# Inverse height transform (p4): 64-row split over bank pairs, with new PSUM bank rotation, waits and bias-matmul placement

A Trainium2 kernel in raw Bass, reviewed for correctness before it was run.

## The reference

~~~python
import numpy as np
import jax
import jax.numpy as jnp
def _softmax(x, axis=-1):
    return jax.nn.softmax(x, axis=axis)
def _gelu(x):
    return jax.nn.gelu(x, approximate=True)
def _silu(x):
    return jax.nn.silu(x)
def _sigmoid(x):
    return jax.nn.sigmoid(x)
def _layernorm(x, axis=-1, eps=1e-05):
    m = jnp.mean(x, axis=axis, keepdims=True)
    v = jnp.var(x, axis=axis, keepdims=True)
    return (x - m) / jnp.sqrt(v + eps)
def _scatter_add(tgt, idx, src, axis=0):
    return tgt.at[idx].add(src)
def _segment_sum(src, seg, n):
    return jax.ops.segment_sum(src, seg, n)
kernel_name = 'mk_conv_preact_d1_conv_nhwc768_r2_8650c2'
def setup_inputs(seed: int=0):
    np.random.seed(seed)
    _w = jnp.asarray
    def _rec_inputs():
        import jax
        import jax.numpy as jnp
        _gk = jax.random.key(seed)
        x = -0.0002221 + 1 * jax.random.normal(jax.random.fold_in(_gk, 1), (8, 32, 32, 384), jnp.float32)
        return x
    x = _rec_inputs()
    def _L0_conv_setup():
        import jax, jax.numpy as jnp
        import numpy as np
        DIM = 384
        NUM_BLOCKS = 4
        BLOCK = DIM // NUM_BLOCKS
        SCALE = 0.02
        def _block_mul(t, w):
            return jnp.einsum('...bd,bdk->...bk', t, w)
        key = jax.random.key(seed)
        ks = jax.random.split(key, 7)
        x = jax.random.normal(ks[0], (8, 32, 32, DIM), dtype=jnp.float32)
        w1 = SCALE * jax.random.normal(ks[1], (2, NUM_BLOCKS, BLOCK, BLOCK), dtype=jnp.float32)
        b1 = SCALE * jax.random.normal(ks[2], (2, NUM_BLOCKS, BLOCK), dtype=jnp.float32)
        w2 = SCALE * jax.random.normal(ks[3], (2, NUM_BLOCKS, BLOCK, BLOCK), dtype=jnp.float32)
        b2 = SCALE * jax.random.normal(ks[4], (2, NUM_BLOCKS, BLOCK), dtype=jnp.float32)
        lim = 1.0 / np.sqrt(DIM)
        bias_w = jax.random.uniform(ks[5], (DIM, DIM), minval=-lim, maxval=lim, dtype=jnp.float32)
        bias_b = jax.random.uniform(ks[6], (DIM,), minval=-lim, maxval=lim, dtype=jnp.float32)
        return {'x': x, 'w1': w1, 'b1': b1, 'w2': w2, 'b2': b2, 'bias_w': bias_w, 'bias_b': bias_b}
    _L0_conv_all = _L0_conv_setup()
    _L0_conv_in = {k: v for k, v in _L0_conv_all.items() if k in ('w1', 'b1', 'w2', 'b2', 'bias_w', 'bias_b')}
    del _L0_conv_all
    return {'x': x, 'L0_conv_w1': _L0_conv_in['w1'], 'L0_conv_b1': _L0_conv_in['b1'], 'L0_conv_w2': _L0_conv_in['w2'], 'L0_conv_b2': _L0_conv_in['b2'], 'L0_conv_bias_w': _L0_conv_in['bias_w'], 'L0_conv_bias_b': _L0_conv_in['bias_b']}
def reference(x, L0_conv_w1, L0_conv_b1, L0_conv_w2, L0_conv_b2, L0_conv_bias_w, L0_conv_bias_b):
    import jax
    import jax.numpy as jnp
    def _L0_conv_ref(x, w1, b1, w2, b2, bias_w, bias_b):
        import jax, jax.numpy as jnp
        import numpy as np
        DIM = 384
        NUM_BLOCKS = 4
        BLOCK = DIM // NUM_BLOCKS
        SCALE = 0.02
        def _block_mul(t, w):
            return jnp.einsum('...bd,bdk->...bk', t, w)
        B, H, W, C = x.shape
        nb = w1.shape[1]
        bs = C // nb
        bias = x @ bias_w.T + bias_b
        xb = x.reshape(B, H, W, nb, bs)
        xf = jnp.fft.rfftn(xb, axes=(1, 2), norm='ortho')
        xr, xi = (xf.real, xf.imag)
        r1 = jax.nn.relu(_block_mul(xr, w1[0]) - _block_mul(xi, w1[1]) + b1[0])
        i1 = jax.nn.relu(_block_mul(xr, w1[1]) + _block_mul(xi, w1[0]) + b1[1])
        r2 = _block_mul(r1, w2[0]) - _block_mul(i1, w2[1]) + b2[0]
        i2 = _block_mul(r2, w2[1]) + _block_mul(i1, w2[0]) + b2[1]
        xc = jax.lax.complex(r2, i2)
        out = jnp.fft.irfftn(xc, s=(H, W), axes=(1, 2), norm='ortho')
        out = out.reshape(B, H, W, C)
        return out + bias
    def _gn(v, G=32, eps=1e-05):
        B_, H_, W_, C_ = v.shape
        g = v.reshape(B_, H_, W_, G, C_ // G)
        m = jnp.mean(g, axis=(1, 2, 4), keepdims=True)
        s = jnp.var(g, axis=(1, 2, 4), keepdims=True)
        return ((g - m) / jnp.sqrt(s + eps)).reshape(v.shape)
    def _ln_c(v, eps=1e-06):
        m = jnp.mean(v, axis=-1, keepdims=True)
        s = jnp.var(v, axis=-1, keepdims=True)
        return (v - m) / jnp.sqrt(s + eps)
    def _ln_t(v, eps=1e-05):
        m = jnp.mean(v, axis=-1, keepdims=True)
        s = jnp.var(v, axis=-1, keepdims=True)
        return (v - m) / jnp.sqrt(s + eps)
    def _to_tokens(v):
        B_, H_, W_, C_ = v.shape
        return v.reshape(B_, H_ * W_, C_)
    def _from_tokens(t, like):
        return t.reshape(like.shape)
    x = x + _L0_conv_ref(_gn(x), L0_conv_w1, L0_conv_b1, L0_conv_w2, L0_conv_b2, L0_conv_bias_w, L0_conv_bias_b)
    return x
_drawn_inputs = setup_inputs
def setup_inputs(seed=0):
    import zlib
    import numpy as np
    out = dict(_drawn_inputs(seed))
    spreads = {}
    factors = {'L0_conv_b1': 8.0}
    for name, (base, spread) in spreads.items():
        noise = np.random.default_rng([zlib.crc32(name.encode()), seed]).standard_normal(out[name].shape)
        drawn = base * np.exp(spread * noise) if base else spread * noise
        out[name] = jnp.asarray(drawn.astype(out[name].dtype))
    for name, factor in factors.items():
        out[name] = (out[name] * factor).astype(out[name].dtype)
    return out
~~~

## The kernel before

This version passed the check below.

Parts that the change does not touch are left out, as marked.

~~~python
import numpy as np
import concourse.bass as bass
from concourse import mybir
from contextlib import ExitStack
BATCHES, SIDE, CH = 8, 32, 384
BLOCKS, BC = 4, 96
GROUP = 12
TILES = 8
NT = 3
KT = NT + 1
PIX = SIDE * SIDE
GN_EPS = 1e-5
LOAD_PIECES = ((0, 0, 96, 0, 0, 0), (0, 96, 128, 0, 1, 0), (1, 0, 64, 0, 1, 32), (1, 64, 128, 1, 0, 0), (2, 0, 32, 1, 0, 64), (2, 32, 128, 1, 1, 0))
WIDE_PIECES = ((0, 0, 64, 0, 0, 0), (1, 0, 64, 0, 1, 32), (1, 64, 128, 1, 0, 0), (2, 64, 128, 1, 1, 32))
SMALL_PIECES = ((0, 64, 96, 0, 0, 64), (0, 96, 128, 0, 1, 0), (2, 0, 32, 1, 0, 64), (2, 32, 64, 1, 1, 0))
ROOT = float(np.sqrt(SIDE))
def by_unit(a):
    a = np.moveaxis(a, -3, -1)
    return np.stack([a[..., 0, :, :, :], np.roll(a[..., 1, :, :, :], 1, axis=-3)], axis=-4)
def fourier_tables():
    w = np.arange(SIDE)
    width = np.zeros((2, 4, SIDE, 2, 2, 2, 16))
# ... lines 23 to 105 left out
Y_SCALE = 64.0
H_SCALE = 32.0
Z_EVAC = 2.0 ** -7
H_EVAC = 1 / H_SCALE
G_EVAC = 2.0 ** -12
W_TOP = 8.0
TAB, TAB16 = {}, {}
TABW = TAB16W = 0
# ... lines 114 to 156 left out
def spectral_block_kernel(nc, x, w1, b1, b1h, w2, w2t, b2, bias_wt, bias_b, tab_d, tab16_d, marks_d, out):
# ... lines 158 to 160 left out
    ALU = mybir.AluOpType
    ACT = mybir.ActivationFunctionType
    AX = mybir.AxisListType
    ctx = ExitStack()
    with ctx:
        def sb(name, shape, dt=f32):
            return ctx.enter_context(nc.sbuf_tensor(name, shape, dt))
        def sem(name):
            return ctx.enter_context(nc.semaphore(name))
# ... lines 170 to 177 left out
        g = sb("g", [128, 2, TILES, CH], f16)
        o_sb = sb("o_sb", [128, TILES, CH])
        tab = sb("tab", [128, TABW])
        tab16 = sb("tab16", [128, 2, TAB16W], f16)
# ... lines 182 to 210 left out
        b2row0 = sb("b2row0", [BC, BLOCKS, 128])
        bias_all = sb("bias_all", [128, CH])
        added = sb("added", [128, 2, CH])
        unscale = sb("unscale", [128, 1])
        def view(buf, at, rows, *dims):
            n = int(np.prod(dims))
            names = "abcd"[:len(dims)]
            flat = buf[0:rows, at:at + n]
            return flat.rearrange(f"k ({' '.join(names)}) -> k {' '.join(names)}", **dict(zip(names, dims)))
        o_words = o_sb[:, :, :].rearrange("k t c -> k (t c)")
        g_words = g[:, :, :, :].rearrange("k s t c -> k (s t c)").bitcast(f32)
        w1raw = view(o_words, 0, 128, BLOCKS, 2, BC)
        biasraw = view(o_words, 768, 128, 3, CH)
        w2raw = view(o_words, 1920, 128, 2, 3, BC)
        w2real = view(o_words, 2496, 128, 2, 3, BC)
        w2f = view(g_words, 0, 128, 2, 2, 4 * BC)
        w2T = view(g_words, 1536, BC, BLOCKS, 2, BC)
        w2imag = view(g_words, 2304, BC, BLOCKS, BC)
        psum = ctx.enter_context(nc.psum_tensor("bank", [128, 8, 512], f32))
        banks = [psum[:, i, :] for i in range(8)]
        y_bank = banks[0:2]
        b_bank = banks[2:5]
        c_bank = banks[5:8]
        def rho_bank(j, more):
            return ((*b_bank[0:2], *y_bank, b_bank[2]) if more else (*b_bank, *c_bank[0:2]))[j % 5]
        def spec_bank(u):
            return (*c_bank, y_bank[0], *b_bank[0:2], *c_bank)[u]
        p1_bank = (y_bank[1], b_bank[2])
        EARLY = 3
        o_bank = [*b_bank, y_bank[1]]
        def g_bank(gi, more):
            return y_bank[gi] if gi < 2 and not more else c_bank[gi % 3]
        x_loaded = [[sem(f"x_loaded{p}{h}") for h in range(2)] for p in range(2)]
        width_in = sem("width_in")
        consts_in = sem("consts_in")
        tables_in = sem("tables_in")
        w1_in = sem("w1_in")
        b1_in = sem("b1_in")
        w2_in = sem("w2_in")
        bias_in = sem("bias_in")
        shift_in = sem("shift_in")
        added_ready = sem("added_ready")
        shift_prod = sem("shift_prod")
        x_shifted = sem("x_shifted")
        y3_ready = sem("y3_ready")
        stored = [sem(f"stored{h}") for h in range(2)]
        w1_zeroed = sem("w1_zeroed")
        zeroed = sem("zeroed")
        w1r_ready = sem("w1r_ready")
# ... lines 260 to 271 left out
        y_prod = sem("y_prod")
        y_raw = sem("y_raw")
        y_sq = sem("y_sq")
        dve_step = sem("dve_step")
# ... lines 276 to 281 left out
        spec_prod = sem("spec_prod")
        spec_sum = sem("spec_sum")
        rh_ready, rl_ready = sem("rh_ready"), sem("rl_ready")
        rho_prod, rhoh_ready, rhol_ready = sem("rho_prod"), sem("rhoh_ready"), sem("rhol_ready")
        g_prod, gh_ready, gl_ready = sem("g_prod"), sem("gh_ready"), sem("gl_ready")
        o_prod = sem("o_prod")
        o_ready = sem("o_ready")
        SHORT_UNITS = (3, 7)
        Y_ITEMS = 2 * NT
        MEANS, MOMENTS, VAR_READ, CENTRED = 4, 15, 16, 23
        NSTEP = 23
        def T(name, rows=128):
            if name in TAB:
                return tab[0:rows, TAB[name][0]:TAB[name][1]]
            return tab16[0:rows, :, TAB16[name][0]:TAB16[name][1]]
        width = T("width").rearrange("k (a m) -> k a m", a=2)
        height = T("height").rearrange("k s (a m) -> k s a m", a=2)
        heightT = T("heightT").rearrange("k s (a m) -> k s a m", a=2)
        xf, xi = T("xf"), T("xi")
        inv, inv_low = (T(name).rearrange("k s (a m) -> k s a m", a=2) for name in ("inv", "inv_low"))
# ... lines 302 to 316 left out
        def w2_loads():
            for tile, first, last, k, ri, ch in LOAD_PIECES:
                of = w2[ri].rearrange("(p k) c n -> k c p n", k=2)[k][ch:ch + last - first]
                yield w2raw[first:last, :, tile, :], of
                if ri:
                    of = w2[0].rearrange("(p k) c n -> k c p n", k=2)[k][ch:ch + last - first]
                    yield w2real[first:last, :, tile, :], of
            for ri in range(2):
                yield w2T[:, :, ri, :], w2t[ri].rearrange("b k n -> k b n")
            yield w2imag[:, :, :], w2[1].rearrange("b k n -> k b n")
        def shift_loads():
            yield b2rows[:, :], b2.rearrange("a b n -> a (b n)")
            yield b2col[:, :], b2[0].rearrange("b n -> n b")
            yield bias_all[:, :], bias_b.rearrange("(o n) -> o n", o=1).to_broadcast([128, CH])
        def bias_loads():
            for q in range(3):
                yield biasraw[q:128:4, :, :], bias_wt[0:288, :].rearrange("(b i q) n -> q i b n", q=3, b=3)[q]
            yield biasraw[3:128:4, :, :], bias_wt[288:384, :].rearrange("(i b) n -> i b n", b=3)
        N_W1, N_B1, N_W2, N_BIAS, N_SHIFT = (len(list(loads())) for loads in (w1_loads, b1_loads, w2_loads, bias_loads, shift_loads))
        N_ZERO = 6
        WIDTH_COLS = TAB["width"][1]
        def place(part, t):
            return (t + part) % 4
        def rho_columns(s, j):
            return rho[:, s, j // 3, j % 3, :, 16:76]
        def rho_sums(bank):
            return bank.rearrange("k (t m) -> k t m", t=TILES)[:, :, 0:60]
        def rho_third(s, half, at):
            return rho[:, s, half, :, :, at:at + 12].rearrange("k b t m -> k (b t) m")
        def full_units(ct):
            one = yraw[:, ct, 0, 0:384]
            return bass.AP(one.tensor, one.offset, [one.ap[0], [640, 2], one.ap[1]])
        def block_columns(bank, blk):
            if blk < 3:
                return bank[:, 0:3 * BC].rearrange("p (q c i) -> p q c i", q=3, c=3)[:, :, blk, :]
            return bank[:, 3 * BC:CH]
        def rho_x(s, half, bank):
            pairs = [(rho[:, s, half, :, :, at:at + 4].rearrange("k a t m -> k (a t) m"), bank[:, of:of + 96].rearrange("k (t m) -> k t m", m=4))
                     for of, at in ((0, 12), (128, 76))]
            return pairs + [(rhoX[:, s, half, :, 12:14], bank[:, 256:352].rearrange("k (a c) -> k a c", a=3)[:, :, 0:2])]
        w1_parts = ([w1R[:, s, :, :, :].rearrange("k b a n -> k (b a n)") for s in range(2)], w1raw.rearrange("k b a n -> k (b a n)"), s1[:, :])
        bias_parts = ([biasw[:, s, :, :].rearrange("k b (q p) -> k b q p", q=4) for s in range(2)], biasraw.rearrange("k b (p q) -> k b q p", q=4), sbias[:, :])
        w2_parts = ([w2s[:, s, :, :, :, :].rearrange("k p a c n -> k (p a c n)") for s in range(2)],
                    w2f.rearrange("k p a n -> k (p a n)"), s2[:, :])
        def w2_form(first_row, last_row, part, slot):
            return w2f[first_row:last_row, :, part, BC * slot:BC * slot + BC].rearrange("k b (q i) -> k b i q", q=3)
        def w2_product(tile):
            bank, at = ((c_bank[0], 0), (c_bank[0], 2 * BC), (c_bank[1], 0))[tile]
            return bank[:, at:at + 2 * BC].rearrange("k (p n) -> k p n", p=2)
        def by_group(v):
            return v.rearrange("k b (i q) -> k b i q", q=3)
        block = ctx.enter_context(nc.Block())
        @block.sync
        def _(sp):
# ... lines 371 to 391 left out
            with nc.allow_non_contiguous_dma(reason="one column of 96 per block"):
                for dst, src in shift_loads():
                    sp.dma_start(dst, src).then_inc(shift_in, 16)
            def store(b, tiles=TILES // 2):
                for t in range(0, TILES, tiles):
                    sp.wait_ge(o_ready, 8 * b + 8 + t + tiles)
                    sp.dma_start(out[b, :, t * CH:(t + tiles) * CH],
# ... lines 399 to 413 left out
            for h in range(2):
                sp.wait_ge(stored[h], 16 * BATCHES + 16 * TILES // 2)
        @block.tensor
        def _(pe):
            def mm(o, lhsT, rhs, start, stop, **kw):
                return nc.tensor.matmul(o, lhsT, rhs, start=start, stop=stop, **kw)
            def p1(b, p, m, first=False):
                h, ct = m // NT, m % NT
                if m >= 2 or not first:
                    pe.wait_ge(y_raw, Y_ITEMS * b + m - 1)
                if m == 0 and not first:
                    pe.wait_ge(o_ready, 8 * b)
# ... lines 426 to 430 left out
                for i in range(4):
                    t = 4 * h + i
                    src = x_sb[p][:, t, 128 * ct:128 * ct + 128]
                    last = mm(p1_bank[m % 2][:, 128 * i:128 * i + 128], src, width[:, 0 if t == 0 else 1, :], True, True)
                last.then_inc(y_prod, 1)
            def group_mean(src, at):
                mm(y_bank[0][:, at:at + NT], own, src[:, 0:NT], True, False)
                return mm(y_bank[0][:, at:at + NT], block3, src[:, NT:NT + 1].to_broadcast([128, NT]), False, True)
            def mean(b):
                pe.wait_ge(y_raw, Y_ITEMS * (b + 1))
                pe.wait_ge(dve_step, NSTEP * b + MEANS)
                group_mean(mc, 0).then_inc(mean_prod, 1)
            def variance(b):
                pe.wait_ge(dve_step, NSTEP * b + MOMENTS)
                group_mean(qv, 8).then_inc(var_prod, 1)
            def mm3(o, S, W, start, stop, **kw):
                mm(o, S[0], W[0], start, False, **kw)
                mm(o, S[0], W[1], False, False, **kw)
                return mm(o, S[1], W[0], False, stop, **kw)
            def c1(b, p, first):
# ... lines 451 to 455 left out
                for u in range(9):
# ... lines 457 to 464 left out
                    else:
                        pe.wait_ge(zh_ready, 9 * b + u - 2)
                        pe.wait_ge(zl_ready, 9 * b + u - 2)
                    bank = b_bank[u % 3]
                    if u < 8:
                        half, t = u // 4, u % 4
                        for k in range(2):
                            blk = 2 * half + k
                            K = 128 if blk < 3 else BC
                            o = bank[:, 192 * k:192 * k + 192]
                            for part, w in ((0, w1R), (1, w1I)):
                                at = 128 * place(part, t)
                                S = [y[p][0:K, s, blk, part, at:at + 128] for s in range(2)]
                                W = [w[0:K, s, blk, :, :].rearrange("k a n -> k (a n)") for s in range(2)]
                                last = mm3(o, S, W, part == 0, part == 1)
                    else:
                        for blk in range(BLOCKS):
                            K = 128 if blk < 3 else BC
                            columns = [[y[p][0:K, s, blk, of, 480 - 384 * of:512 - 384 * of] for s in range(2)] for of in range(2)]
                            for part, of in ((0, 0), (0, 1), (1, 0), (1, 1)):
                                at = 64 * part + 32 * of
                                W = [w1R[0:K, s, blk, part, :] for s in range(2)]
                                last = mm3(bank[at:at + 32, 96 * blk:96 * blk + 96], columns[of], W, True, True)
                    last.then_inc(z_prod, 1)
            def p3_half(b, half, first):
                if half == 0:
# ... lines 491 to 494 left out
                    pe.wait_ge(gh_ready, 8 * b + 8)
                    pe.wait_ge(gl_ready, 8 * b + 8)
                    pe.wait_ge(dve_step, NSTEP * b + VAR_READ)
                    pe.wait_ge(zh_ready, 9 * b + 4)
                    pe.wait_ge(zl_ready, 9 * b + 4)
                else:
                    pe.wait_ge(spec_sum, 9 * b + 2)
                    pe.wait_ge(zh_ready, 9 * b + 8)
                    pe.wait_ge(zl_ready, 9 * b + 8)
                for of, w in ((0, 0), (0, 1), (1, 0)):
                    for t in (3, 0, 1, 2):
                        for slot in range(3 if t == 3 else 4):
                            rows = slice(32 * slot, 32 * slot + 32)
                            last = mm(spec_bank(4 * half + slot)[32 * t:32 * t + 32, 0:CH], height[rows, w, 0, rows],
                                      z[rows, of, 4 * half + t, :], of == 0 and w == 0, of == 1, skip_group_check=True)
                            if of == 1 and t == 2:
                                last.then_inc(spec_prod, 1)
            def p3_last(b):
                pe.wait_ge(spec_sum, 9 * b + 3)
                pe.wait_ge(zh_ready, 9 * b + 9)
                pe.wait_ge(zl_ready, 9 * b + 9)
                mm3(spec_bank(8)[:, 0:CH], [xf[:, s, :] for s in range(2)], [z[:, s, 8, :] for s in range(2)], True, True).then_inc(spec_prod, 1)
            def p4(b, p, more, first):
                for j in range(8):
                    if j == 3:
                        c2_bias(b, p, 0 if more else 2, more, first)
                    if j == 3 and more:
                        pe.wait_ge(y_raw, Y_ITEMS * (b + 1) + 5)
                    elif j == 4 and more:
                        pe.wait_ge(y_raw, Y_ITEMS * (b + 2))
                    elif j in (3, 4) and not more:
                        pe.wait_ge(spec_sum, 9 * b + 4 + j)
                    elif j < 2:
                        pe.wait_ge(spec_sum, 9 * b + 5 + j)
                    elif j == 2 and more:
                        pe.wait_ge(spec_sum, 9 * b + 4)
                    elif j == 2:
                        pe.wait_ge(zh_ready, 9 * b + 9)
                        pe.wait_ge(zl_ready, 9 * b + 9)
                    elif j > 4:
                        pe.wait_ge(rhoh_ready, 8 * b + j - 4)
                        pe.wait_ge(rhol_ready, 8 * b + j - 4)
                    if j in (0, 3, 6):
                        pe.wait_ge(rh_ready, 9 * b + (4, 8, 9)[j // 3])
                        pe.wait_ge(rl_ready, 9 * b + (4, 8, 9)[j // 3])
                    bank = rho_bank(j, more)
                    if j < 6:
                        ti = j % 3
                        for t in range(4):
                            u = 4 * (j // 3) + t
                            o = bank.rearrange("k (c u m) -> k c u m", u=4, m=4)[:, :, t, :]
                            last = mm3(o, [r[:, s, u, 128 * ti:128 * ti + 128] for s in range(2)],
                                       [heightT[:, s, int(u in SHORT_UNITS), :] for s in range(2)], True, True, skip_group_check=True)
                    else:
                        half = j - 6
                        for pieces in (WIDE_PIECES, SMALL_PIECES):
                            for of, w in ((0, 0), (0, 1), (1, 0)):
                                for tile, first_row, last_row, k, ri, ch in pieces:
                                    at = BC * (2 * half + k) + ch
                                    last = mm(bank[first_row:last_row, 0:384].rearrange("k (a t c) -> k a t c", a=3, c=32)[:, :, tile, :],
                                              r[:, of, 8, at:at + last_row - first_row], xi[:, w, 96 * ri:96 * ri + 96], of == 0 and w == 0, of == 1, skip_group_check=True)
                    last.then_inc(rho_prod, 1)
            def c2_bias(b, p, gi, more, first, cts=range(NT)):
                if first and gi == 0:
                    pe.wait_ge(bias_ready, 1 + NT)
                if gi == 0 and not more:
                    pe.wait_ge(spec_sum, 9 * b + 4)
                elif gi == 1 and not more:
                    pass
                elif gi < 3:
                    pe.wait_ge(spec_sum, 9 * b + 7 + gi)
                else:
                    pe.wait_ge(gh_ready, 8 * b + 8 + gi - 2)
                    pe.wait_ge(gl_ready, 8 * b + 8 + gi - 2)
                bank = g_bank(gi, more)
                for ct in cts:
                    for of, w in ((0, 0), (0, 1), (1, 0)):
                        for part in range(2):
                            mm(bank[64 * part:64 * part + 64, 0:CH], y[p][:, of, ct, part, gi:512:8], biasw[:, w, ct, :],
                               ct == 0 and of == 0 and w == 0, False, skip_group_check=True)
            def c2_rho(b, gi, more, first):
                if first and gi == 0:
                    pe.wait_ge(w2_ready, 2)
                bank = g_bank(gi, more)
                for half in range(2):
                    for slot, tile, k in ((0, 0, 0), (1, 1, 0), (2, 1, 1), (3, 2, 1)):
                        columns = block_columns(bank, 2 * half + k)
                        for of, w in ((0, 0), (0, 1), (1, 0)):
                            if gi == 0:
                                mm(columns[64:128], rhoX[:, of, half, tile, :], w2s[:, w, half, 0, slot, :], False, False, skip_group_check=True)
                            for part in range(2):
                                at = 16 * (1 - part)
                                last = mm(columns[64 * part:64 * part + 64], rho[:, of, half, tile, gi, at:at + 64],
                                          w2s[:, w, half, part, slot, :], False, half == 1 and slot == 3 and of == 1, skip_group_check=True)
                last.then_inc(g_prod, 1)
            def p6(b, tiles):
                for t in tiles:
                    if t >= 4:
                        pe.wait_ge(o_ready, 8 * b + 8 + t - 3)
                    pe.wait_ge(gh_ready, 8 * b + 8 + t + 1)
                    pe.wait_ge(gl_ready, 8 * b + 8 + t + 1)
                    bank, table = o_bank[t % 4][:, 0:CH], 0 if t == 0 else 1
                    mm(bank, inv[:, 0, table, :], g[:, 0, t, :], True, False)
                    mm(bank, inv[:, 1, table, :], g[:, 0, t, :], False, False)
                    mm(bank, inv_low[:, 0, table, :], g[:, 1, t, :], False, True).then_inc(o_prod, 1)
            def image(b, p, more=True, first=False):
                c1(b, p, first)
                for m in range(Y_ITEMS):
                    if more:
                        p1(b + 1, 1 - p, m)
                    if m == 0:
                        p3_half(b, 1, first)
                    if m == 2:
                        p3_last(b)
                    if not more and m > 2:
                        c2_bias(b, p, 0, more, first, cts=[m - 3])
                p4(b, p, more, first)
                for gi in range(1, 3 if more else 2):
                    c2_bias(b, p, gi, more, first)
                pe.wait_ge(rhoh_ready, 8 * b + 8)
                pe.wait_ge(rhol_ready, 8 * b + 8)
                for gi in range(8):
                    if gi >= 3:
                        c2_bias(b, p, gi, more, first)
                    if gi == 7:
                        p6(b, range(EARLY))
                    c2_rho(b, gi, more, first)
                    if gi == 1 and more:
                        mean(b + 1)
                    if gi == 3 and more:
                        variance(b + 1)
                p6(b, range(EARLY, TILES))
            pe.wait_ge(width_in, 16)
            for m in range(Y_ITEMS):
                p1(0, 0, m, first=True)
            pe.wait_ge(consts_in, 16)
            mean(0)
            variance(0)
            pe.wait_ge(w2_in, 16 * N_W2)
            for pieces in (WIDE_PIECES, SMALL_PIECES):
                for tile, first_row, last_row, k, ri, ch in pieces:
                    for half in range(2):
                        blk = 2 * half + k
                        last = mm(w2_product(tile)[first_row:last_row, half, :], w2T[:, blk, ri, ch:ch + last_row - first_row],
                                  w2imag[:, blk, :], True, True, skip_group_check=True)
            last.then_inc(w2_prod, 1)
            pe.wait_ge(shift_in, 16 * N_SHIFT)
            pe.wait_ge(added_ready, 1)
            mm(c_bank[2][:, 0:CH], T("impulse", 2), b2rows[:, :], True, False, skip_group_check=True)
            for blk in range(BLOCKS):
                last = mm(c_bank[2][:, BC * blk:BC * blk + BC], b2row0[:, blk, :], w2imag[:, blk, :], False, blk == BLOCKS - 1, skip_group_check=True)
            last.then_inc(shift_prod, 1)
            image(0, 0, first=True)
            for b in range(1, BATCHES - 1):
                image(b, b % 2)
            image(BATCHES - 1, 1, more=False)
        @block.gpsimd
        def _(pool):
# ... lines 653 to 668 left out
            for b in range(BATCHES):
                pool.wait_ge(y_prod, Y_ITEMS * (b + 1))
                tiles = x_sb[b % 2]
                nc.gpsimd.tensor_tensor(tiles[:, 0, :], tiles[:, 0, :], added[:, 0, :], ALU.add).then_inc(x_shifted, 1)
                nc.gpsimd.tensor_tensor(tiles[:, 1:TILES, :], tiles[:, 1:TILES, :], added[:, 1:2, :].to_broadcast([128, TILES - 1, CH]), ALU.add).then_inc(x_shifted, 1)
        @block.scalar
        def _(act):
            def y_copy(b, m):
                h, ct = m // NT, m % NT
                act.wait_ge(y_prod, Y_ITEMS * b + m + 1)
                nc.scalar.activation(yraw[:, ct, :, :].rearrange("k a (m t) -> k (a m) t", t=TILES)[:, :, 4 * h:4 * h + 4],
                                     p1_bank[m % 2][:, :].rearrange("k (t m) -> k m t", t=4), ACT.Copy).then_inc(y_raw, 1)
            def square(b, ct):
                act.wait_ge(y_raw, Y_ITEMS * b + NT + ct + 1)
                columns = yraw[:, ct, :, :].rearrange("k a m -> k (a m)")
                if ct:
# ... lines 685 to 699 left out
            def r_high(b, u):
                rows = BC if u in SHORT_UNITS else 128
                act.wait_ge(spec_sum, 9 * b + u + 1)
                nc.scalar.activation(r[0:rows, 0, u, :], rsum[0:rows, u, :], ACT.Relu).then_inc(rh_ready, 1)
            def weight_high(dst, src, scale, ready):
                nc.scalar.activation(dst[0], src, ACT.Copy, scale=scale).then_inc(ready, 1)
            def image(b, p, more=True, first=False):
                for u in range(9):
                    act.wait_ge(z_prod, 9 * b + u + 1)
                    nc.scalar.activation(z[:, 0, u, :], b_bank[u % 3][:, 0:CH], ACT.Copy, scale=Z_EVAC).then_inc(zh_ready, 1)
                    if u >= 6:
                        r_high(b, u - 6)
# ... lines 712 to 720 left out
                for j in range(8):
                    act.wait_ge(rho_prod, 8 * b + j + 1)
                    bank = rho_bank(j, more)
                    if j < 6:
                        nc.scalar.activation(rho_columns(0, j), rho_sums(bank), ACT.Copy, scale=H_EVAC).then_inc(rhoh_ready, 1)
                        if j % 3 == 2:
                            act.wait_ge(rhoh_ready, 8 * b + j + 1)
                            nc.scalar.activation(rho_third(0, j // 3, 0), rho_third(0, j // 3, 64), ACT.Copy)
                    else:
                        for to, of in rho_x(0, j - 6, bank):
                            last = nc.scalar.activation(to, of, ACT.Copy, scale=H_EVAC)
                        last.then_inc(rhoh_ready, 1)
                if more:
                    square(b + 1, 0)
# ... lines 735 to 766 left out
        def _(dve):
# ... lines 768 to 774 left out
            def bc(a):
                return a[:, 0:NT].rearrange("k (c o m) -> k c o m", o=1, m=1).to_broadcast([128, NT, 2, 32])
            def low(out, value, factor, high):
                return nc.vector.scalar_tensor_tensor(out=out, in0=value, scalar=factor, in1=high, op0=ALU.mult, op1=ALU.subtract)
            def channel_means(b):
                dve.wait_ge(y_raw, Y_ITEMS * (b + 1))
                step(nc.vector.tensor_tensor(xs1[:, :, :, :], xcols(), constb, ALU.mult))
                stat(b, 1)
# ... lines 783 to 832 left out
            def spectrum_sum(b, u):
                rows = BC if u in SHORT_UNITS else 128
                dve.wait_ge(spec_prod, 9 * b + u + 1)
                nc.vector.scalar_tensor_tensor(out=rsum[0:rows, u, :], in0=spec_bank(u)[0:rows, 0:CH], scalar=H_EVAC,
                                               in1=b1s[0:rows, u // 4, :], op0=ALU.mult, op1=ALU.add).then_inc(spec_sum, 1)
            def r_low(b, u):
                rows = BC if u in SHORT_UNITS else 128
                dve.wait_ge(spec_sum, 9 * b + u + 1)
                dve.wait_ge(rh_ready, 9 * b + u + 1)
                nc.vector.scalar_tensor_tensor(out=r[0:rows, 1, u, :], in0=rsum[0:rows, u, :], scalar=0.0, in1=r[0:rows, 0, u, :],
                                               op0=ALU.max, op1=ALU.subtract).then_inc(rl_ready, 1)
            def g_low(b, gi, more):
# ... lines 845 to 857 left out
            def image(b, p, more=True, first=False):
                for u in range(9):
                    dve.wait_ge(z_prod, 9 * b + u + 1)
                    dve.wait_ge(zh_ready, 9 * b + u + 1)
                    low(z[:, 1, u, :], b_bank[u % 3][:, 0:CH], Z_EVAC, z[:, 0, u, :]).then_inc(zl_ready, 1)
                    if first and u == 1:
                        largest_weight()
                    if first and u == 3:
                        largest_bias()
                    if first and u == 4:
                        scale_b1()
                    if u >= 5:
                        spectrum_sum(b, u - 5)
                for u in range(4):
                    r_low(b, u)
                spectrum_sum(b, 4)
                spectrum_sum(b, 5)
                if first:
                    second_scales()
                for u in range(6, 9):
                    spectrum_sum(b, u)
                    r_low(b, u - 2)
                    if first and u == 7:
                        bias_low(*bias_parts, bias_ready)
                r_low(b, 7)
                r_low(b, 8)
                if first:
                    weight_low(*w2_parts, w2_ready)
                for j in range(8):
                    dve.wait_ge(rho_prod, 8 * b + j + 1)
                    dve.wait_ge(rhoh_ready, 8 * b + j + 1)
                    bank = rho_bank(j, more)
                    if j < 6:
                        low(rho_columns(1, j), rho_sums(bank), H_EVAC, rho_columns(0, j)).then_inc(rhol_ready, 1)
                        if j % 3 == 2:
                            dve.wait_ge(rhol_ready, 8 * b + j + 1)
                            nc.vector.tensor_copy(rho_third(1, j // 3, 0), rho_third(1, j // 3, 64))
                    else:
                        for (to, of), (high, _) in zip(rho_x(1, j - 6, bank), rho_x(0, j - 6, bank)):
                            last = low(to, of, H_EVAC, high)
                        last.then_inc(rhol_ready, 1)
                if more:
                    channel_means(b + 1)
                g_low(b, 0, more)
                if more:
                    moments(b + 1)
                g_low(b, 1, more)
                g_low(b, 2, more)
                if more:
                    scales(b + 1)
                g_low(b, 3, more)
                for gi in range(4, 7):
                    if more:
                        y_low(b + 1, 1 - p, gi - 4)
                    g_low(b, gi, more)
                for t in range(EARLY):
                    add_x(b, p, t)
                g_low(b, 7, more)
                for t in range(EARLY, TILES):
                    add_x(b, p, t)
            nc.vector.memset(w1raw[:, :, :, :], 0.0).then_inc(w1_zeroed, 1)
# ... lines 919 to 938 left out
            def first_scale():
                dve.wait_ge(zeroed, N_ZERO)
                dve.wait_ge(consts_in, 16)
                dve.wait_ge(w1_in, 16 * (N_W1 + 1))
                do(nc.vector.tensor_reduce(extreme[:, 0:1], w1raw[:, :, :, :], AX.XYZ, ALU.max, apply_absolute_value=True))
                do(nc.vector.tensor_reduce(extreme[0:2 * BLOCKS, 1:2], b1small[:, :], AX.X, ALU.max, apply_absolute_value=True))
                nc.vector.tensor_tensor(extreme[:, 0:2], extreme[:, 0:2], coef[:, 0:2], ALU.mult).then_inc(peak_ready, 1)
                scale_of(0, peaks1[:, :], s1[:, :])
# ... lines 947 to 950 left out
            def weight_low(dst, src, scale, ready):
                dve.wait_ge(ready, 1)
                low(dst[1], src, scale, dst[0]).then_inc(ready, 1)
            def bias_low(dst, src, scale, ready):
                dve.wait_ge(ready, 1)
                for ct in range(NT):
                    low(dst[1][:, ct], src[:, ct], scale, dst[0][:, ct]).then_inc(ready, 1)
            def second_forms():
                dve.wait_ge(w2_prod, 1)
                for part in range(2):
                    for slot, tile, first_row, last_row in ((0, 0, 0, 128), (1, 1, 0, 64), (2, 1, 64, 128), (3, 2, 0, 128)):
                        rows = slice(first_row, last_row)
                        to, signs = w2_form(first_row, last_row, part, slot), sign[rows, tile:tile + 1]
                        if part == 0:
                            nc.vector.tensor_scalar(to, by_group(w2raw[rows, :, tile, :]), signs, None, ALU.mult).then_inc(w2_forms, 1)
                            continue
                        for half in range(2):
                            nc.vector.scalar_tensor_tensor(out=to[:, half], in0=by_group(w2_product(tile)[rows])[:, half], scalar=signs,
                                                           in1=by_group(w2real[rows, :, tile, :])[:, half], op0=ALU.mult, op1=ALU.add).then_inc(w2_forms, 1)
            def shift_rows():
                dve.wait_ge(shift_in, 16 * N_SHIFT)
# ... lines 972 to 993 left out
            def largest_weight():
                dve.wait_ge(w2_forms, 12)
                nc.vector.tensor_reduce(extreme[:, 2:3], w2f[:, :, :, :], AX.XYZ, ALU.max, apply_absolute_value=True).then_inc(second_largest, 1)
            def largest_bias():
                dve.wait_ge(bias_in, 16 * N_BIAS)
                nc.vector.tensor_reduce(extreme[:, 3:4], biasraw[:, :, :], AX.XY, ALU.max, apply_absolute_value=True).then_inc(second_largest, 1)
            def second_scales():
                scale_of(1, peaks2[:, :], s2[:, :])
# ... lines 1002 to 1023 left out
def kernel(x, L0_conv_w1, L0_conv_b1, L0_conv_w2, L0_conv_b2, L0_conv_bias_w, L0_conv_bias_b):
# ... lines 1025 to 1041 left out
    for name, a in given.items():
        arrays[f"in_{name}"] = a
        args.append(nc.dram_tensor(f"in_{name}", a.shape, mybir.dt.from_np(a.dtype), kind="ExternalInput").ap())
    args.append(nc.dram_tensor("out_0", (BATCHES, 128, TILES * CH), mybir.dt.float32, kind="ExternalOutput").ap())
# ... lines 1046 to 1054 left out
~~~

## The change

The inverse height transform is block-diagonal over groups of 32 rows, so each full 128-row product is split into two 64-row products. These address the upper and lower halves of the PE array and write two different PSUM banks, so they can overlap and each streams half as many columns. The evacuation reads both banks of a pair at once on ScalarE and in two pieces on VectorE, and places them in `rho[..., 16:80]`. The bank rotation of `p4`, its waits and the `c2_bias` calls are rearranged so that bias matmuls fill the time while a bank pair is drained.

~~~diff
--- before.py
+++ after.py
@@ -231,9 +231,12 @@
         y_bank = banks[0:2]
         b_bank = banks[2:5]
         c_bank = banks[5:8]
         def rho_bank(j, more):
-            return ((*b_bank[0:2], *y_bank, b_bank[2]) if more else (*b_bank, *c_bank[0:2]))[j % 5]
+            if j < 6:
+                at = (2, 0 if more else 4)[j % 2]
+                return psum[:, at:at + 2, :]
+            return (b_bank[2] if more else c_bank[1], b_bank[0])[j - 6]
         def spec_bank(u):
             return (*c_bank, y_bank[0], *b_bank[0:2], *c_bank)[u]
         p1_bank = (y_bank[1], b_bank[2])
         EARLY = 3
@@ -337,11 +340,11 @@
         WIDTH_COLS = TAB["width"][1]
         def place(part, t):
             return (t + part) % 4
         def rho_columns(s, j):
-            return rho[:, s, j // 3, j % 3, :, 16:76]
+            return rho[:, s, j // 3, j % 3, :, 16:80].rearrange("k t (a m) -> k a t m", a=2)
         def rho_sums(bank):
-            return bank.rearrange("k (t m) -> k t m", t=TILES)[:, :, 0:60]
+            return bank[:, :, 0:256].rearrange("k a (t m) -> k a t m", t=TILES)
         def rho_third(s, half, at):
             return rho[:, s, half, :, :, at:at + 12].rearrange("k b t m -> k (b t) m")
         def full_units(ct):
             one = yraw[:, ct, 0, 0:384]
@@ -515,37 +518,46 @@
                 pe.wait_ge(zl_ready, 9 * b + 9)
                 mm3(spec_bank(8)[:, 0:CH], [xf[:, s, :] for s in range(2)], [z[:, s, 8, :] for s in range(2)], True, True).then_inc(spec_prod, 1)
             def p4(b, p, more, first):
                 for j in range(8):
-                    if j == 3:
-                        c2_bias(b, p, 0 if more else 2, more, first)
-                    if j == 3 and more:
+                    if j in (2, 4, 6):
+                        gi = j // 2 - 1
+                        if more:
+                            c2_bias(b, p, gi, more, first)
+                        elif gi:
+                            c2_bias(b, p, 3 - gi, more, first)
+                    if j == 0:
+                        pe.wait_ge(spec_sum, 9 * b + 6)
+                    elif j == 1 and more:
                         pe.wait_ge(y_raw, Y_ITEMS * (b + 1) + 5)
-                    elif j == 4 and more:
-                        pe.wait_ge(y_raw, Y_ITEMS * (b + 2))
-                    elif j in (3, 4) and not more:
-                        pe.wait_ge(spec_sum, 9 * b + 4 + j)
-                    elif j < 2:
-                        pe.wait_ge(spec_sum, 9 * b + 5 + j)
-                    elif j == 2 and more:
-                        pe.wait_ge(spec_sum, 9 * b + 4)
-                    elif j == 2:
+                    elif j == 1:
                         pe.wait_ge(zh_ready, 9 * b + 9)
                         pe.wait_ge(zl_ready, 9 * b + 9)
-                    elif j > 4:
-                        pe.wait_ge(rhoh_ready, 8 * b + j - 4)
-                        pe.wait_ge(rhol_ready, 8 * b + j - 4)
+                        pe.wait_ge(spec_sum, 9 * b + 7)
+                    elif j < 6:
+                        pe.wait_ge(rhoh_ready, 8 * b + j - 1)
+                        pe.wait_ge(rhol_ready, 8 * b + j - 1)
+                    elif j == 6 and more:
+                        pe.wait_ge(y_raw, Y_ITEMS * (b + 2))
+                    elif j == 6:
+                        pe.wait_ge(spec_sum, 9 * b + 8)
+                    else:
+                        pe.wait_ge(rhoh_ready, 8 * b + 5)
+                        pe.wait_ge(rhol_ready, 8 * b + 5)
                     if j in (0, 3, 6):
                         pe.wait_ge(rh_ready, 9 * b + (4, 8, 9)[j // 3])
                         pe.wait_ge(rl_ready, 9 * b + (4, 8, 9)[j // 3])
                     bank = rho_bank(j, more)
                     if j < 6:
                         ti = j % 3
                         for t in range(4):
                             u = 4 * (j // 3) + t
-                            o = bank.rearrange("k (c u m) -> k c u m", u=4, m=4)[:, :, t, :]
-                            last = mm3(o, [r[:, s, u, 128 * ti:128 * ti + 128] for s in range(2)],
-                                       [heightT[:, s, int(u in SHORT_UNITS), :] for s in range(2)], True, True, skip_group_check=True)
+                            for of, w in ((0, 0), (0, 1), (1, 0)):
+                                for h in range(2):
+                                    rows = slice(64 * h, 64 * h + 64)
+                                    table = heightT[rows, w, int(u in SHORT_UNITS), :].rearrange("k (t c) -> k t c", t=TILES)[:, :, 8 * h:8 * h + 8]
+                                    o = bank[:, h, 0:256].rearrange("k (c u m) -> k c u m", u=4, m=4)[:, :, t, :]
+                                    last = mm(o, r[rows, of, u, 128 * ti:128 * ti + 128], table, of == 0 and w == 0, of == 1, skip_group_check=True)
                     else:
                         half = j - 6
                         for pieces in (WIDE_PIECES, SMALL_PIECES):
                             for of, w in ((0, 0), (0, 1), (1, 0)):
@@ -608,10 +620,8 @@
                         p3_last(b)
                     if not more and m > 2:
                         c2_bias(b, p, 0, more, first, cts=[m - 3])
                 p4(b, p, more, first)
-                for gi in range(1, 3 if more else 2):
-                    c2_bias(b, p, gi, more, first)
                 pe.wait_ge(rhoh_ready, 8 * b + 8)
                 pe.wait_ge(rhol_ready, 8 * b + 8)
                 for gi in range(8):
                     if gi >= 3:
@@ -887,9 +897,10 @@
                     dve.wait_ge(rho_prod, 8 * b + j + 1)
                     dve.wait_ge(rhoh_ready, 8 * b + j + 1)
                     bank = rho_bank(j, more)
                     if j < 6:
-                        low(rho_columns(1, j), rho_sums(bank), H_EVAC, rho_columns(0, j)).then_inc(rhol_ready, 1)
+                        low(rho_columns(1, j)[:, 0], rho_sums(bank)[:, 0], H_EVAC, rho_columns(0, j)[:, 0])
+                        low(rho_columns(1, j)[:, 1], rho_sums(bank)[:, 1], H_EVAC, rho_columns(0, j)[:, 1]).then_inc(rhol_ready, 1)
                         if j % 3 == 2:
                             dve.wait_ge(rhol_ready, 8 * b + j + 1)
                             nc.vector.tensor_copy(rho_third(1, j // 3, 0), rho_third(1, j // 3, 64))
                     else:
~~~

## The check

The check is the build for the chip, then a run in the instruction-level simulator with its race detector on. The run must end, and the outputs must be finite and agree with the reference within bounds. The ways it can end:

A. it passes
B. a data race: two accesses to the same memory (SBUF, PSUM or DRAM) that nothing orders, a PSUM bank conflict among them
C. a semaphore race: a wait that different increments can meet, or an increment or clear that is not ordered with a wait and can change what the wait sees
D. deadlock or hang: instructions wait on each other for ever, whether the build finds the cycle, the simulator stops, or the run times out
E. NaN or inf turns up in an output or on the way
F. wrong values: finite, but they differ from the reference by more than the check allows
G. a read of memory that was never written or still holds another tile's data, or an access out of bounds
H. the build refuses the kernel: no space, an operand or instruction that the hardware rules do not allow, or a check of the builder such as low-precision accumulation
I. the chip stops the program with an error

## The review, before the run

**PSUM banks.** For j<6, even j uses banks 2,3. Odd j uses banks 0,1 (more) or 4,5 (last image).
- j=0: banks 2,3 last held `spec_bank(4)` and `spec_bank(5)`. `spec_sum >= 9b+6` covers both.
- j=1, more: bank 0 held `spec_bank(3)`, already covered. Bank 1 held p1 item 4, covered by `y_raw >= 6(b+1)+5`.
- j=1, last image: bank 4 held z unit 8, covered by `zh_ready`/`zl_ready` 9b+9. Bank 5 held `spec_bank(6)`, covered by 9b+7.
- j=2..5: `rhoh_ready`/`rhol_ready >= 8b+j-1` means item j-2, the previous user of the pair, is drained.
- j=6: bank 4 waits for all six p1 items; bank 6 in the last image waits for `spec_sum` 9b+8.
- j=7: bank 2 was last used by j=4, and 8b+5 covers it.
- `c2_bias` in p4 uses banks 5,6,7 (more) or 7 and 1 (last image). None is a live rho bank. Every gi is still issued once.

**Row tiles.** The two 64-row tiles always write different banks, so no two row tiles meet in one bank. Each accumulation group keeps its start, middle and stop.

**Layout.** The table slice `[:, :, 8h:8h+8]` gives column 8T+4c+m, and `o` has the same flat order. `rho_sums` index 32T+16c+4t+m lands at 16+32h+16c+4t+m, the old position. The 32-row blocks are separate width frequencies, so dropping the cross-block products is sound.

**Operands.** The ScalarE copy has three free dimensions, as `bias_parts` already has. The VectorE op is split to two free dimensions, as in `bias_low`. Rows 96:128 of the short units were already read by the old matmul.

**Counts and deadlock.** There is still one `rhoh_ready` and one `rhol_ready` per j. The earlier `c2_bias` waits need only `spec_sum` and `bias_ready`, both produced before the rho loops. No cycle found.

**rho in SBUF: least trusted.** `rho_columns` grew from 16:76 to 16:80. Columns 76:80 belong to `rho_x`, which writes `rho[:, s, half, :, :, 76:80]` for all three tiles at j=6 (half 0) and j=7 (half 1). The column write at j<6 and the later `rho_x` write now overlap, and VectorE's `low` reads `rho_columns(0, j)` between them.

- Write after write on one engine: at j=2 and j=5 each engine waits for its own `8b+j+1`, so this is ordered.
- Half 0, VectorE read against ScalarE write: the ScalarE write at j=6 needs `rho_prod` 8b+7. PE reached it after j=5 waited for `rhol_ready >= 8b+4`, so VectorE items 0..3 are done. Safe.
- Half 1: the ScalarE write at j=7 needs only `rho_prod >= 8b+8`. PE j=7 waits for `rhoh_ready`/`rhol_ready >= 8b+5`, which proves VectorE items 0..4. Item 5 is not covered.

VectorE's second `low` at j=5 takes `rho_columns(0, 5)[:, 1]`, columns 48:80 of half 1, tile 2, as in1. ScalarE's j=7 activation with at=76 overwrites columns 76:80 of that tile.

The only signal that this read has finished is `rhol_ready` 8b+6. Nothing on ScalarE waits for it, and PE waits past it only after p4 (8b+8). ScalarE's own wait at j=5 is on `rhoh_ready`, which says nothing of VectorE. PE j=6 waits on `y_raw` or `spec_sum` and on `rh_ready`/`rl_ready`, so it does not help.

In time the 24 matmuls of j=7 probably hide this, and the bytes are later replaced by right values, so the output may well be correct. It is still a write after read between two engines that nothing orders, in every image. The old 16:76 range never touched these columns, so the old waits did not have to cover it.

**Numerics.** The same three fp16 products are summed; no new risk seen.

A 8%, B 84%, C 1%, D 1%, E 1%, F 2%, G 1%, H 2%, I 0%.

Forecast: B.

## The result

The version failed with a data race.

~~~text
RaceCondition: Single-core race (core 0)
WRITE(rho) without proper synchronization with prior op READ(rho) which is DVE instruction #122, but this WRITE is only synchronized with DVE instructions through #120.
Prior Instruction I-10481 : DVE TensorScalarPtr out=[dt.float16@rho_set+7088:[[7680, 128], [80, 8], [1, 32]]] in=[dt.float32@bank_set+512:[[4096, 128], [1, 256]], 0.03125, dt.float16@rho_set+3248:[[7680, 128], [80, 8], [1, 32]]] op0=AluOpType.mult reverse0=False op1=AluOpType.subtract reverse1=False apply_transpose=False is_tensor_scalar_addr=False is_scalar_tensor_tensor=True is_tensor_tensor_scan=False negate_second_output=False  update:S[rhol_ready]++1
Current Instruction I-9466 : ACT Activation out=[dt.float16@rho_set+1996:[[7680, 128], [80, 24], [1, 4]]] in=[dt.float32@bank_set+1152:[[4096, 128], [1, 96]], 0, 0.03125, 0] func=ActivationFunctionType.Copy 
~~~

## The repair

A later version passed the same check. Against the failing version:

~~~diff
--- before.py
+++ after.py
@@ -893,19 +893,19 @@
                 r_low(b, 8)
                 if first:
                     weight_low(*w2_parts, w2_ready)
                 for j in range(8):
                     dve.wait_ge(rho_prod, 8 * b + j + 1)
                     dve.wait_ge(rhoh_ready, 8 * b + j + 1)
                     bank = rho_bank(j, more)
                     if j < 6:
                         low(rho_columns(1, j)[:, 0], rho_sums(bank)[:, 0], H_EVAC, rho_columns(0, j)[:, 0])
-                        low(rho_columns(1, j)[:, 1], rho_sums(bank)[:, 1], H_EVAC, rho_columns(0, j)[:, 1]).then_inc(rhol_ready, 1)
+                        low(rho_columns(1, j)[:, 1, :, 0:28], rho_sums(bank)[:, 1, :, 0:28], H_EVAC, rho_columns(0, j)[:, 1, :, 0:28]).then_inc(rhol_ready, 1)
                         if j % 3 == 2:
                             dve.wait_ge(rhol_ready, 8 * b + j + 1)
                             nc.vector.tensor_copy(rho_third(1, j // 3, 0), rho_third(1, j // 3, 64))
                     else:
                         for (to, of), (high, _) in zip(rho_x(1, j - 6, bank), rho_x(0, j - 6, bank)):
                             last = low(to, of, H_EVAC, high)
                         last.then_inc(rhol_ready, 1)
                 if more:
                     channel_means(b + 1)
~~~

## Why

**The fault.** The change widens `rho_columns` from columns 16:76 to `16:80`. Columns 76:80 belong to `rho_x`, whose second pair `(128, 76)` writes `rho[:, s, half, :, :, 76:80]` for all three tiles of a half. Before the change the two ranges were disjoint, so no wait had to order them. Now VectorE's `low(rho_columns(1, j)[:, 1], ..., rho_columns(0, j)[:, 1])` reads columns 48:80 of the high part, and ScalarE writes 76:80 of the same rows.

**Reading the message.** One partition of `rho` is 7680 elements. The strides are 3840 for `s`, 1920 for the half, 640 for the tile and 80 for a row.
- The prior read is at 3248 = 1920 + 2·640 + 48: `s` 0, half 1, tile 2, columns 48 to 79. Its PSUM input starts at 512, which is bank 1. That is the second `low` of j=5 in an image with `more` true, since the last image would use bank 5.
- The current write is at 1996 = 1920 + 76, with 24 rows of 4: `s` 0, half 1, all three tiles, columns 76 to 79. Its input starts at 1152 = 2·512 + 128, which is bank 2 from column 128. That is the second activation of `rho_x(0, 1, bank)` at j=7.

**Why nothing orders them.** ScalarE at j=7 waits only on `rho_prod` 8b+8. PE raises that count after `pe.wait_ge(rhol_ready, 8 * b + 5)`, which proves VectorE items 0 to 4. The end of item 5 is `rhol_ready` 8b+6. PE waits past that only after `p4`, and ScalarE's j loop waits only on `rho_prod` and its own `rhoh_ready`. The message says the write is synchronised through DVE #120 while the read is #122. That fits item 4 being covered and the two `low` calls of item 5 not.

Half 0 is ordered by the code. Its last read is at j=2, and PE waits for `rhol_ready` 8b+4 at j=5, before it issues j=6.

**The repair.** The single changed line cuts all three operands of the second `low` to `0:28`, so that call touches columns 48:76 only. It no longer reads `s` 0 columns 76:80, and it no longer writes `s` 1 columns 76:80 before `rho_x` does. This is a cure. The conflicting access is gone, and it did no useful work, because `rho_x` supplies those columns for both parts before PE reads `rho`. No semaphore was added.

ScalarE still writes 16:80 at j<6 and overwrites 76:80 later. Both writes are on one engine, and its wait on `rhoh_ready` at `j % 3 == 2` separates them. The bank rotation, the row split, the PE waits and the moved `c2_bias` calls are untouched by the repair, and the repaired version passes with them.

Making ScalarE wait for `rhol_ready` 8b+6 before the j=7 writes would also order the pair (not run).

**Not settled.** The message does not name the image; the input bank shows that `more` is true. The detector names one pair. The last image has the same j=7 wait, but no report shows it.

## On a chip

By the code the output should not suffer: a mistimed read would spoil only `rho` `s` 1, half 1, tile 2, columns 76:80, and VectorE rewrites those at j=7 before PE passes `rhol_ready` 8b+8. The architecture overview of the Trainium skill calls unsynchronised concurrent access to one memory a real hazard, so the missing order is real on the chip too. No chip run is shown.

## The review in hindsight

The review forecast B and named the pair that the tool reported: the j=5 read of columns 48:80 of half 1, tile 2 on VectorE against the j=7 write of 76:80 on ScalarE.

Two steps decided it. The first set the new range against its neighbour: "`rho_columns` grew from 16:76 to 16:80. Columns 76:80 belong to `rho_x`". The second did not stop at the overlap but counted the wait: "which proves VectorE items 0..4. Item 5 is not covered." Working both halves separately kept half 0, which is ordered through PE's wait at j=5, from hiding half 1, which is not.

It also saw that the output might still be correct and kept B over F. The report bears out B; it does not show the output. The PSUM rotation, which most of the diff concerns, was closed bank by bank and did not fail.

## What to carry to other kernels

When a slice is widened to make a shape regular, list every other reader and writer of the added elements. The old waits were sized for the old range and may not order the new overlap. For each such pair, find the semaphore count that marks the end of the earlier access and check that the later engine reaches at least that count, directly or through a third engine. Count it for the last trip as well as the first, since here half 0 was covered and half 1 fell one item short. An unordered access to bytes that are rewritten later still counts as a race. Where the overlapping elements are not needed, as here, cutting the access back can remove the race without a new wait; the overlaps that remain still have to be checked.
